# Last tile of each turn in `tile_pass`: gather, weighting and matmul handed over in four parts with their own semaphores

A Trainium2 kernel in raw Bass, reviewed for correctness before it was run.

## The reference

~~~python
import numpy as np
import jax
import jax.numpy as jnp
def _softmax(x, axis=-1):
    return jax.nn.softmax(x, axis=axis)
def _gelu(x):
    return jax.nn.gelu(x, approximate=True)
def _silu(x):
    return jax.nn.silu(x)
def _sigmoid(x):
    return jax.nn.sigmoid(x)
def _layernorm(x, axis=-1, eps=1e-05):
    m = jnp.mean(x, axis=axis, keepdims=True)
    v = jnp.var(x, axis=axis, keepdims=True)
    return (x - m) / jnp.sqrt(v + eps)
def _scatter_add(tgt, idx, src, axis=0):
    return tgt.at[idx].add(src)
def _segment_sum(src, seg, n):
    return jax.ops.segment_sum(src, seg, n)
kernel_name = 'mk_gnn_preln_d4_gnn_r8_3c9b1d'
def setup_inputs(seed: int=0):
    np.random.seed(seed)
    _w = jnp.asarray
    def _rec_inputs():
        import jax
        import jax.numpy as jnp
        _gk = jax.random.key(seed)
        x = -0.0003713 + 1 * jax.random.normal(jax.random.fold_in(_gk, 1), (6250, 128), jnp.float32)
        src = jax.random.randint(jax.random.fold_in(_gk, 2), (100000,), 0, 6250, jnp.int32)
        dst = jax.random.randint(jax.random.fold_in(_gk, 3), (100000,), 0, 6250, jnp.int32)
        _o = jnp.argsort(dst, stable=True)
        src = src[_o]
        dst = dst[_o]
        edge_type_2 = jax.random.randint(jax.random.fold_in(_gk, 12), (100000,), 0, 2, jnp.int32)
        edge_weight1 = jax.random.uniform(jax.random.fold_in(_gk, 13), (100000, 1), jnp.float32, 0.0, 1)
        return (x, src, dst, edge_type_2, edge_weight1)
    x, src, dst, edge_type_2, edge_weight1 = _rec_inputs()
    def _L0_gnn_setup():
        import jax, jax.numpy as jnp
        import numpy as np
        N_NODES = 12500
        N_EDGES = 200000
        NODE_DIM = 128
        HIDDEN = 128
        N_LAYERS = 4
        LN_EPS = 1e-05
        def _layernorm(x, g, b):
            mu = jnp.mean(x, axis=-1, keepdims=True)
            var = jnp.mean(jnp.square(x - mu), axis=-1, keepdims=True)
            return (x - mu) * jax.lax.rsqrt(var + LN_EPS) * g + b
        key = jax.random.key(seed)
        ks = jax.random.split(key, 16)
        s = 1.0 / np.sqrt(HIDDEN)
        inp = {'x': jax.random.normal(ks[0], (N_NODES, NODE_DIM), dtype=jnp.float32), 'edge_index': jax.random.randint(ks[1], (2, N_EDGES), 0, N_NODES, dtype=jnp.int64), 'Wn': jax.random.normal(ks[2], (NODE_DIM, HIDDEN), dtype=jnp.float32) / np.sqrt(NODE_DIM), 'bn': jnp.zeros((HIDDEN,), dtype=jnp.float32), 'WQ': jax.random.normal(ks[3], (N_LAYERS, HIDDEN, HIDDEN), dtype=jnp.float32) * s, 'bQ': jnp.zeros((N_LAYERS, HIDDEN), dtype=jnp.float32), 'WK': jax.random.normal(ks[4], (N_LAYERS, HIDDEN, HIDDEN), dtype=jnp.float32) * s, 'bK': jnp.zeros((N_LAYERS, HIDDEN), dtype=jnp.float32), 'WV': jax.random.normal(ks[5], (N_LAYERS, HIDDEN, HIDDEN), dtype=jnp.float32) * s, 'bV': jnp.zeros((N_LAYERS, HIDDEN), dtype=jnp.float32), 'WO': jax.random.normal(ks[6], (N_LAYERS, HIDDEN, HIDDEN), dtype=jnp.float32) * s, 'bO': jnp.zeros((N_LAYERS, HIDDEN), dtype=jnp.float32), 'ln_g': jnp.ones((N_LAYERS, HIDDEN), dtype=jnp.float32), 'ln_b': jnp.zeros((N_LAYERS, HIDDEN), dtype=jnp.float32), 'Wout': jax.random.normal(ks[7], (HIDDEN, NODE_DIM), dtype=jnp.float32) * s, 'bout': jnp.zeros((NODE_DIM,), dtype=jnp.float32)}
        return inp
    _L0_gnn_all = _L0_gnn_setup()
    _L0_gnn_in = {k: v for k, v in _L0_gnn_all.items() if k in ('Wn', 'bn', 'WQ', 'bQ', 'WK', 'bK', 'WV', 'bV', 'WO', 'bO', 'ln_g', 'ln_b', 'Wout', 'bout')}
    del _L0_gnn_all
    def _L1_gnn_setup():
        import jax, jax.numpy as jnp
        import numpy as np
        N, E, C, H = (12500, 75000, 128, 8)
        D = C // H
        REL_EDGE_TYPE = (1, 0)
        key = jax.random.key(seed)
        ks = jax.random.split(key, 16)
        s = 1.0 / np.sqrt(C)
        sd = 1.0 / np.sqrt(D)
        return {'x': jax.random.normal(ks[0], (N, C), jnp.float32), 'edge_index': jax.random.randint(ks[1], (2, E), 0, N), 'edge_type': jax.random.randint(ks[2], (E,), 0, 2), 'Wk': jax.random.normal(ks[3], (C, C), jnp.float32) * s, 'bk': jnp.zeros((C,), jnp.float32), 'Wq': jax.random.normal(ks[4], (C, C), jnp.float32) * s, 'bq': jnp.zeros((C,), jnp.float32), 'Wv': jax.random.normal(ks[5], (C, C), jnp.float32) * s, 'bv': jnp.zeros((C,), jnp.float32), 'a_rel': jax.random.normal(ks[6], (2, H, D, D), jnp.float32) * sd, 'm_rel': jax.random.normal(ks[7], (2, H, D, D), jnp.float32) * sd, 'p_rel': jnp.ones((2, H), jnp.float32), 'Wa': jax.random.normal(ks[8], (C, C), jnp.float32) * s, 'ba': jnp.zeros((C,), jnp.float32), 'skip': jnp.zeros((), jnp.float32)}
    _L1_gnn_all = _L1_gnn_setup()
    _L1_gnn_in = {k: v for k, v in _L1_gnn_all.items() if k in ('Wk', 'bk', 'Wq', 'bq', 'Wv', 'bv', 'a_rel', 'm_rel', 'p_rel', 'Wa', 'ba', 'skip')}
    del _L1_gnn_all
    def _L2_gnn_setup():
        import jax, jax.numpy as jnp
        import numpy as np
        N_NODES = 12500
        N_EDGES = 78125
        D_FEAT = 128
        OUT_DIM = 128
        key = jax.random.key(seed)
        k1, k2, k3, k4 = jax.random.split(key, 4)
        feature = jax.random.normal(k1, (N_NODES, D_FEAT), dtype=jnp.float32)
        relation_weight = jax.random.uniform(k2, (N_EDGES, 1), dtype=jnp.float32)
        relation_indices = jax.random.randint(k3, (2, N_EDGES), 0, N_NODES, dtype=jnp.int32)
        W = jax.random.normal(k4, (2 * D_FEAT, OUT_DIM), dtype=jnp.float32) * 0.05
        b = jnp.zeros((OUT_DIM,), dtype=jnp.float32)
        return {'feature': feature, 'relation_weight': relation_weight, 'W': W, 'b': b, 'relation_indices': relation_indices}
    _L2_gnn_all = _L2_gnn_setup()
    _L2_gnn_in = {k: v for k, v in _L2_gnn_all.items() if k in ('W', 'b')}
    del _L2_gnn_all
    def _L3_gnn_setup():
        import jax, jax.numpy as jnp
        import numpy as np
        N_NODES = 6250
        N_EDGES = 75000
        IN_CH = 128
        OUT_CH = 128
        key = jax.random.key(seed)
        k1, k2, k3, k4 = jax.random.split(key, 4)
        x = jax.random.normal(k1, (N_NODES, IN_CH), dtype=jnp.float32)
        edge_index = jax.random.randint(k2, (2, N_EDGES), 0, N_NODES, dtype=jnp.int64)
        W = jax.random.normal(k3, (OUT_CH, IN_CH), dtype=jnp.float32) * (1.0 / np.sqrt(IN_CH))
        b = jax.random.normal(k4, (OUT_CH,), dtype=jnp.float32) * 0.01
        return {'x': x, 'edge_index': edge_index, 'W': W, 'b': b}
    _L3_gnn_all = _L3_gnn_setup()
    _L3_gnn_in = {k: v for k, v in _L3_gnn_all.items() if k in ('W', 'b')}
    del _L3_gnn_all
    return {'x': x, 'src': src, 'dst': dst, 'edge_type_2': edge_type_2, 'edge_weight1': edge_weight1, 'L0_gnn_Wn': _L0_gnn_in['Wn'], 'L0_gnn_bn': _L0_gnn_in['bn'], 'L0_gnn_WQ': _L0_gnn_in['WQ'], 'L0_gnn_bQ': _L0_gnn_in['bQ'], 'L0_gnn_WK': _L0_gnn_in['WK'], 'L0_gnn_bK': _L0_gnn_in['bK'], 'L0_gnn_WV': _L0_gnn_in['WV'], 'L0_gnn_bV': _L0_gnn_in['bV'], 'L0_gnn_WO': _L0_gnn_in['WO'], 'L0_gnn_bO': _L0_gnn_in['bO'], 'L0_gnn_ln_g': _L0_gnn_in['ln_g'], 'L0_gnn_ln_b': _L0_gnn_in['ln_b'], 'L0_gnn_Wout': _L0_gnn_in['Wout'], 'L0_gnn_bout': _L0_gnn_in['bout'], 'L1_gnn_Wk': _L1_gnn_in['Wk'], 'L1_gnn_bk': _L1_gnn_in['bk'], 'L1_gnn_Wq': _L1_gnn_in['Wq'], 'L1_gnn_bq': _L1_gnn_in['bq'], 'L1_gnn_Wv': _L1_gnn_in['Wv'], 'L1_gnn_bv': _L1_gnn_in['bv'], 'L1_gnn_a_rel': _L1_gnn_in['a_rel'], 'L1_gnn_m_rel': _L1_gnn_in['m_rel'], 'L1_gnn_p_rel': _L1_gnn_in['p_rel'], 'L1_gnn_Wa': _L1_gnn_in['Wa'], 'L1_gnn_ba': _L1_gnn_in['ba'], 'L1_gnn_skip': _L1_gnn_in['skip'], 'L2_gnn_W': _L2_gnn_in['W'], 'L2_gnn_b': _L2_gnn_in['b'], 'L3_gnn_W': _L3_gnn_in['W'], 'L3_gnn_b': _L3_gnn_in['b']}
def reference(x, src, dst, edge_type_2, edge_weight1, L0_gnn_Wn, L0_gnn_bn, L0_gnn_WQ, L0_gnn_bQ, L0_gnn_WK, L0_gnn_bK, L0_gnn_WV, L0_gnn_bV, L0_gnn_WO, L0_gnn_bO, L0_gnn_ln_g, L0_gnn_ln_b, L0_gnn_Wout, L0_gnn_bout, L1_gnn_Wk, L1_gnn_bk, L1_gnn_Wq, L1_gnn_bq, L1_gnn_Wv, L1_gnn_bv, L1_gnn_a_rel, L1_gnn_m_rel, L1_gnn_p_rel, L1_gnn_Wa, L1_gnn_ba, L1_gnn_skip, L2_gnn_W, L2_gnn_b, L3_gnn_W, L3_gnn_b):
    import jax
    import jax.numpy as jnp
    def _L0_gnn_ref(x, edge_index, Wn, bn, WQ, bQ, WK, bK, WV, bV, WO, bO, ln_g, ln_b, Wout, bout):
        import jax, jax.numpy as jnp
        import numpy as np
        N_NODES = 12500
        N_EDGES = 200000
        NODE_DIM = 128
        HIDDEN = 128
        N_LAYERS = 4
        LN_EPS = 1e-05
        def _layernorm(x, g, b):
            mu = jnp.mean(x, axis=-1, keepdims=True)
            var = jnp.mean(jnp.square(x - mu), axis=-1, keepdims=True)
            return (x - mu) * jax.lax.rsqrt(var + LN_EPS) * g + b
        n = x.shape[0]
        src, dst = (edge_index[0], edge_index[1])
        scale = 1.0 / np.sqrt(HIDDEN)
        h = x @ Wn + bn
        for l in range(N_LAYERS):
            Q = h @ WQ[l] + bQ[l]
            K = h @ WK[l] + bK[l]
            V = h @ WV[l] + bV[l]
            scores = jnp.sum(Q[dst] * K[src], axis=-1) * scale
            seg_max = jax.ops.segment_max(scores, dst, num_segments=n)
            e = jnp.exp(scores - seg_max[dst])
            seg_sum = jax.ops.segment_sum(e, dst, num_segments=n)
            attn = e / seg_sum[dst]
            messages = jax.ops.segment_sum(attn[:, None] * V[src], dst, num_segments=n)
            out = messages @ WO[l] + bO[l]
            h = _layernorm(h + out, ln_g[l], ln_b[l])
        return h @ Wout + bout
    def _L1_gnn_ref(x, edge_index, edge_type, Wk, bk, Wq, bq, Wv, bv, a_rel, m_rel, p_rel, Wa, ba, skip):
        import jax, jax.numpy as jnp
        import numpy as np
        N, E, C, H = (12500, 75000, 128, 8)
        D = C // H
        REL_EDGE_TYPE = (1, 0)
        n = x.shape[0]
        k = (x @ Wk + bk).reshape(n, H, D)
        q = (x @ Wq + bq).reshape(n, H, D)
        v = (x @ Wv + bv).reshape(n, H, D)
        src, dst = (edge_index[0], edge_index[1])
        q_dst = q[dst]
        scale = 1.0 / jnp.sqrt(jnp.asarray(D, x.dtype))
        out = jnp.zeros((n, H, D), x.dtype)
        for r in range(2):
            mask = edge_type == REL_EDGE_TYPE[r]
            k_r = jnp.einsum('nhd,hde->nhe', k, a_rel[r])
            v_r = jnp.einsum('nhd,hde->nhe', v, m_rel[r])
            score = jnp.sum(q_dst * k_r[src], axis=-1) * p_rel[r] * scale
            score = jnp.where(mask[:, None], score, -jnp.inf)
            m = jax.ops.segment_max(score, dst, num_segments=n)
            m = jnp.where(jnp.isfinite(m), m, 0.0)
            e = jnp.where(mask[:, None], jnp.exp(score - m[dst]), 0.0)
            den = jax.ops.segment_sum(e, dst, num_segments=n)
            alpha = e / jnp.where(den[dst] > 0, den[dst], 1.0)
            msg = v_r[src] * alpha[..., None]
            out = out + jax.ops.segment_sum(msg, dst, num_segments=n)
        out = out.reshape(n, C)
        out = jax.nn.gelu(out, approximate=False) @ Wa + ba
        a = jax.nn.sigmoid(skip)
        return a * out + (1.0 - a) * x
    def _L2_gnn_ref(feature, relation_weight, W, b, relation_indices):
        import jax, jax.numpy as jnp
        import numpy as np
        N_NODES = 12500
        N_EDGES = 78125
        D_FEAT = 128
        OUT_DIM = 128
        dst = relation_indices[0]
        src = relation_indices[1]
        n = feature.shape[0]
        feat_n = feature[src] * relation_weight
        seg_sum = jax.ops.segment_sum(feat_n, dst, num_segments=n)
        seg_cnt = jax.ops.segment_sum(jnp.ones((src.shape[0], 1), feat_n.dtype), dst, num_segments=n)
        neigh_mean = seg_sum / jnp.maximum(seg_cnt, 1.0)
        h = jnp.concatenate([feature, neigh_mean], axis=-1)
        return h @ W + b
    def _L3_gnn_ref(x, edge_index, W, b):
        import jax, jax.numpy as jnp
        import numpy as np
        N_NODES = 6250
        N_EDGES = 75000
        IN_CH = 128
        OUT_CH = 128
        row, col = (edge_index[0], edge_index[1])
        n = x.shape[0]
        deg = jax.ops.segment_sum(jnp.ones_like(row, dtype=x.dtype), row, num_segments=n)
        deg_inv_sqrt = jnp.where(deg > 0, jax.lax.rsqrt(jnp.where(deg > 0, deg, 1.0)), 0.0)
        norm = deg_inv_sqrt[row] * deg_inv_sqrt[col]
        msgs = norm[:, None] * x[col]
        agg = jax.ops.segment_sum(msgs, row, num_segments=n)
        return agg @ W.T + b
    edge_index = jnp.stack([src, dst])
    h = jnp.maximum(_layernorm(x, axis=-1), 0.0)
    x = x + _L0_gnn_ref(h, edge_index, L0_gnn_Wn, L0_gnn_bn, L0_gnn_WQ, L0_gnn_bQ, L0_gnn_WK, L0_gnn_bK, L0_gnn_WV, L0_gnn_bV, L0_gnn_WO, L0_gnn_bO, L0_gnn_ln_g, L0_gnn_ln_b, L0_gnn_Wout, L0_gnn_bout)
    h = jnp.maximum(_layernorm(x, axis=-1), 0.0)
    x = x + _L1_gnn_ref(h, edge_index, edge_type_2, L1_gnn_Wk, L1_gnn_bk, L1_gnn_Wq, L1_gnn_bq, L1_gnn_Wv, L1_gnn_bv, L1_gnn_a_rel, L1_gnn_m_rel, L1_gnn_p_rel, L1_gnn_Wa, L1_gnn_ba, L1_gnn_skip)
    h = jnp.maximum(_layernorm(x, axis=-1), 0.0)
    x = x + _L2_gnn_ref(h, edge_weight1, L2_gnn_W, L2_gnn_b, edge_index)
    h = jnp.maximum(_layernorm(x, axis=-1), 0.0)
    x = x + _L3_gnn_ref(h, edge_index, L3_gnn_W, L3_gnn_b)
    return x
_drawn_inputs = setup_inputs
def setup_inputs(seed=0):
    import zlib
    import numpy as np
    out = dict(_drawn_inputs(seed))
    spreads = {'L0_gnn_bn': (0.0, 0.1),
     'L0_gnn_bQ': (0.0, 0.8),
     'L0_gnn_bK': (0.0, 0.8),
     'L0_gnn_bV': (0.0, 0.1),
     'L0_gnn_bO': (0.0, 0.1),
     'L0_gnn_ln_g': (1.0, 0.2),
     'L0_gnn_ln_b': (0.0, 0.1),
     'L0_gnn_bout': (0.0, 0.1),
     'L1_gnn_bk': (0.0, 0.8),
     'L1_gnn_bq': (0.0, 0.8),
     'L1_gnn_bv': (0.0, 0.308),
     'L1_gnn_p_rel': (1.0, 0.6),
     'L1_gnn_ba': (0.0, 0.298),
     'L2_gnn_b': (0.0, 0.1)}
    factors = {'edge_weight1': 3.517,
     'L1_gnn_Wk': 4.636,
     'L1_gnn_Wq': 4.502,
     'L1_gnn_a_rel': 4.501,
     'L3_gnn_b': 8.0}
    for name, (base, spread) in spreads.items():
        noise = np.random.default_rng([zlib.crc32(name.encode()), seed]).standard_normal(out[name].shape)
        drawn = base * np.exp(spread * noise) if base else spread * noise
        out[name] = jnp.asarray(drawn.astype(out[name].dtype))
    for name, factor in factors.items():
        out[name] = (out[name] * factor).astype(out[name].dtype)
    return out
~~~

## The kernel before

This version passed the check below.

Parts that the change does not touch are left out, as marked.

~~~python
from contextlib import ExitStack
import numpy as np
import concourse.bass as bass
from concourse import mybir
F32 = mybir.dt.float32
BF16 = mybir.dt.bfloat16
I32 = mybir.dt.int32
F16 = mybir.dt.float16
ALU = mybir.AluOpType
ACT = mybir.ActivationFunctionType
AX = mybir.AxisListType
RMAX = bass.bass_isa.ReduceOp.max
P = 128
N = 6250
E = 100000
T = -(-N // P)
NPAD = T * P
PAD_ROW = N
LAST = N - (T - 1) * P
CH = 8
NCH = -(-E // (P * 2 * CH)) * 2 * CH
ECOL = NCH + 4 * CH
EFULL = E // NCH
EREST = E - EFULL * NCH
WHOLE = EFULL // 16 * 16
S = 16
LEAST = 8
PAIRS = S // 2
D_HEAD = 16
NSLOT = E + T * LEAST
EPOCH = 512
NEP = -(-NSLOT // (2 * S * EPOCH))
NG = 2 * EPOCH * NEP
PIECE = 16
REC = 4
BIG = float(2.0 ** 100)
DEGCAP = 2000
SCHED = NEP + 2
LEAST_PAIRS = -(-(-(-E // P)) // (2 * S))
RUN = 64
RUNG = 60
RUNC = RUNG * S
RING = 7
SPARE = (NG + RUNG) * P * S
FAR = float(2 ** 20)
# ... lines 46 to 58 left out
def open_stage(nc, ctx, names):
    names = [*dict.fromkeys([*names, "passed"])]
    sems = {n: ctx.enter_context(nc.semaphore(fresh(nc, n))) for n in names}
# ... lines 62 to 69 left out
def buf(nc, ctx, name, shape, dtype=F32):
    return ctx.enter_context(nc.sbuf_tensor(fresh(nc, name), shape, dtype))
def psum(nc, ctx, name, shape, dtype=F32):
    return ctx.enter_context(nc.psum_tensor(fresh(nc, name), shape, dtype))
# ... lines 74 to 199 left out
LEVELS = 40
WORDS = 1024
MAPP = NG * S // WORDS
HALF = float(2.0 ** 98)
# ... lines 204 to 477 left out
def lay_runs(nc, k, runs, list_d):
    with ExitStack() as s:
        m = open_stage(nc, s, ["own", "blank", "taken", "masked", "ready", "stored"] + [f"got{r}" for r in range(RING)])
        got = [m[f"got{r}"] for r in range(RING)]
        run = [buf(nc, s, f"run{r}", [P, RUN * REC]) for r in range(RING)]
        mask = buf(nc, s, "run_mask", [P, T, RUN])
# ... lines 484 to 488 left out
        with nc.Block() as block:
            @block.gpsimd
            def _(pool):
                pool.iota(count[:], [[1, RUN]], base=0, channel_multiplier=0, allow_small_or_imprecise_dtypes=True).then_inc(m["blank"], 1)
                for t in range(T):
                    if t >= RING:
                        pool.wait_ge(m["taken"], t - RING + 1)
                    pool.indirect_dma_start(run[t % RING][:], None, runs.records_d, bass.IndirectOffsetOnAxis(runs.start[:, t:t + 1], 0)
                                            ).then_inc(got[t % RING], 16)
            @block.vector
            def _(dve):
# ... lines 500 to 505 left out
                for t in range(T):
                    column = dve.value_load(runs.column[0:1, t:t + 1], min_val=0, max_val=RUNC)
                    dve.wait_ge(got[t % RING], 16 * (t // RING + 1))
                    own.wait()
                    own(dve.tensor_tensor(laid[:, ds(column, RUN), :], run[t % RING][:].rearrange("p (c r) -> p c r", r=REC),
# ... lines 511 to 526 left out
def place_edges(nc, k, key_f, oh, place, records, ell_d, plan):
    G2 = 2 * CH
    HC = CH // 2
    with ExitStack() as s:
# ... lines 531 to 558 left out
        def at(column):
            return nc.s_assert_within(first + column, 0, ECOL - CH, skip_runtime_bounds_check_because=
                                      "the first column is over zero only where a single step is run")
        with nc.Block() as block:
            @block.vector
            def _(dve):
# ... lines 565 to 573 left out
                PER = CH + 11
# ... lines 575 to 613 left out
            def _(pe):
# ... lines 615 to 617 left out
                def turn_hot(q, c):
                    return pe.transpose(ps_ht[:, c // HC, ds(c % HC * P, P)], oh[q][:, 0:P, c], k.ident_bf[:])
                def spread_keys(c):
                    return pe.matmul(ps_row[:, c, :], k.chsel[:, c, :], partsT[:], start=True, stop=True)
                pe.wait_ge(m["zeroed"], 1)
                pe.wait_ge(m["table_set"], 3)
# ... lines 624 to 675 left out
                    act.copy(hotT[q][:, c:c + 2, :], ps_ht[:, c // HC, ds(c % HC * P, 2 * P)].rearrange("p (c l) -> p c l", c=2)
                             ).then_inc(m["hotT_sb"], 1)
                keys_in(1, 0, first)
                keys_over(1)
                for c in range(0, CH, 2):
                    hot_over(0, c // HC + 1, c)
                with act.Fori(0, steps) as i:
                    for q in range(2):
                        g = i * 2 + (q + 1)
                        for c in range(CH):
                            act.wait_ge(m["added"], i * G2 + (q * CH + c + 1))
                            act.copy(table[(c + 1) % 2][:, 0, :], ps_cnt[:, 0:T]).then_inc(m["snapped"], 1)
                            if c == 0:
                                act.wait_ge(m["ranked"], g)
                                keys_in(g + 1, 1 - q, at(i * G2 + (q + 1) * CH))
                            if c == 2:
                                keys_over(g + 1)
                            if c >= 4:
                                hot_over(1 - q, i * 4 + (q * 2 + 2 + c // 2 - 1), 2 * c - 8)
            @block.gpsimd
            def _(pool):
                pool.wait_ge(m["table_set"], 3)
                for q in range(2):
                    pool.dma_start(k.scrap_d[q], warm[:]).then_inc(scat[q], 16)
                with pool.Fori(0, steps) as i:
                    for q in range(2):
                        pool.wait_ge(m["addressed"], i * 2 + (q + 1))
                        pool.sem_inc(m["passed"], 1)
                        for c in range(CH):
                            pool.indirect_dma_start(ell_d, bass.IndirectOffsetOnAxis(idx[q][:, c:c + 1], 0),
                                                    rec[q][:, c, :], None).then_inc(scat[q], 16)
                ended = pool.value_load(plan[0:1, 1:2], min_val=1, max_val=NCH // G2)
                for q in range(2):
                    pool.wait_ge(scat[q], 16 + ended * CH * 16)
        close_stage(nc, m)
GC = 17
CHUNK = P * GC
CHUNKS = -(-E // CHUNK)
REGION = (CHUNKS + 1) * CHUNK
SC = 16
SW = 80
TURNS = 18
SORT_STEPS = 17
SCOL = NCH + 3 * SC
ROWS2 = 2 * T
KEEP = 13
LIST2 = P + ROWS2 * REGION
LO1 = 2 * P
def list2_buffers(nc, c):
    so = Bag()
    so.store = buf(nc, c, "src_store", [P, 3, SCOL])
    so.hi, so.facts = so.store[:, 0], so.store[:, 1:3]
    so.earlier = buf(nc, c, "sort_earlier", [P, P])
    so.earlier_bf = buf(nc, c, "sort_earlier_bf", [P, P], BF16)
    so.one_bf = buf(nc, c, "sort_one", [P, 1], BF16)
    so.slot_no = buf(nc, c, "sort_slot_no", [P, SW])
    so.keep = buf(nc, c, "sort_keep", [P, KEEP, SC])
    so.lane = buf(nc, c, "sort_lane", [P, 1])
    so.start = buf(nc, c, "sort_start", [ROWS2, 1])
    so.base = buf(nc, c, "sort_base", [ROWS2, 1])
    so.most = buf(nc, c, "sort_most", [ROWS2, 1])
    so.idx = buf(nc, c, "sort_idx", [ROWS2, 1], I32)
    so.stretch = buf(nc, c, "sort_stretch", [ROWS2, SW])
    so.list_d = nc.dram_tensor("list_out_d", [LIST2, 1], F32, kind="Internal").ap()
    so.regions_d = so.list_d[P:LIST2].rearrange("(q x) r -> q (x r)", q=ROWS2)
    return so
def list2_setup(nc, k, so):
    with ExitStack() as s:
        m = open_stage(nc, s, ["own", "made", "blanked"])
        ki = buf(nc, s, "src_i", [P, ECOL], I32)
        hi = buf(nc, s, "src_hi_i", [P, ECOL], I32)
        lo = buf(nc, s, "src_lo", [P, ECOL])
        blank = buf(nc, s, "list_blank", [ROWS2, 2 * CHUNK])
# ... lines 749 to 787 left out
def place_rest(nc, k, so, sched, chunks):
    with ExitStack() as s:
# ... lines 790 to 829 left out
        def within(value, most):
            return nc.s_assert_within(value, 0, most, skip_runtime_bounds_check_because=
                                      "the first one is over zero only where a single step is run")
        m = open_stage(nc, s, ["own", "set", "blanked", "hot", "counted", "addressed", "scattered", "passed"])
# ... lines 834 to 842 left out
        with nc.Block() as block:
            @block.vector
            def _(dve):
# ... lines 846 to 848 left out
                PER = 7
# ... lines 850 to 869 left out
                    dve.wait_ge(m["scattered"], i * 32 + 32)
                    dve.tensor_copy(idx[:, 0:1], place[:]).then_inc(m["addressed"], 1)
                    dve.tensor_scalar(idx[:, 1:2], place[:], float(T * REGION), None, ALU.add).then_inc(m["addressed"], 1)
                    dve.tensor_copy(rec[:], so.facts[:, :, ds(col, 1)].rearrange("p r a -> p (r a)")).then_inc(m["addressed"], 1)
            @block.tensor
            def _(pe):
                with pe.Fori(0, steps) as i:
                    pe.wait_ge(m["hot"], i + 1)
                    pe.matmul(counts[:, 0, 0:T], so.earlier[:], hot[:], start=True, stop=True)
                    pe.matmul(counts[:, 1, 0:T], k.ones[:], hot[:], start=True, stop=True).then_inc(m["counted"], 1)
            @block.sync
            def _(sp):
                sp.wait_ge(m["set"], 1)
                sp.sem_inc(m["passed"], 1)
                with sp.Fori(0, blanks) as i:
                    sp.dma_start(so.regions_d[:, ds(within(blank_at + i, CHUNKS) * CHUNK, CHUNK)], blank[:]).then_inc(m["blanked"], 16)
                    sp.wait_ge(m["blanked"], i * 16 + 16)
                    sp.sem_inc(m["passed"], 1)
                sp.sem_inc(m["set"], 1)
            @block.gpsimd
            def _(pool):
                pool.dma_start(so.list_d[0:P], so.lane[:]).then_inc(m["scattered"], 32)
                pool.wait_ge(m["scattered"], 32)
                pool.wait_ge(m["set"], 2)
                with pool.Fori(0, steps) as i:
                    pool.wait_ge(m["addressed"], i * 3 + 3)
                    pool.sem_inc(m["passed"], 1)
                    for r in range(2):
                        pool.indirect_dma_start(so.list_d, bass.IndirectOffsetOnAxis(idx[:, r:r + 1], 0), rec[:, r:r + 1], None
                                                ).then_inc(m["scattered"], 16)
                ended = pool.value_load(plan[0:1, 1:2], min_val=1, max_val=NCH)
                pool.wait_ge(m["scattered"], ended * 32 + 32)
        close_stage(nc, m)
def tile_pass(nc, k, mode, table_d, regions_d, chunks):
    with ExitStack() as s:
        m = open_stage(nc, s, ["own", "zeroed", "hot", "weighted", "summed", "taken", "got0", "got1", "passed", "halves",
                               "unpacked"] + [f"listed{g}" for g in range(NGT)])
        listed = [m[f"listed{g}"] for g in range(NGT)]
        got = [m["got0"], m["got1"]]
        packed = buf(nc, s, "tile_packed", [P, 2, T, GC])
        meta = buf(nc, s, "tile_meta", [P, T, GC], I32)
        halves = buf(nc, s, "tile_halves", [P, 2, T, GC], I32)
        lane_no = buf(nc, s, "tile_lane_no", [P, T, GC])
        rows = [buf(nc, s, f"tile_rows{q}", [P, GC, P + 1]) for q in range(2)]
        wide = [buf(nc, s, f"tile_wide{q}", [P, GC, P + 1]) for q in range(2)] if mode == "weigh" else rows
        iota_p = buf(nc, s, "iota_p", [P, P])
        spare = k.acc[:].rearrange("p t w -> p (t w)")[:, T * (P + 1):T * (P + 1) + 2 * GC * P].rearrange("p (q c j) -> p q c j", c=GC, j=P)
        total = psum(nc, s, "tile_sums", [P, 2, 512], F32)
        order = psum(nc, s, "tile_order", [P, P], F32)
        turns = nc.values_load(chunks[0:1, 0:1], min_val=1, max_val=CHUNKS)
        with nc.Block() as block:
            @block.gpsimd
            def _(pool):
                pool.iota(iota_p[:], [[1, P]], base=1, channel_multiplier=0, allow_small_or_imprecise_dtypes=True).then_inc(m["zeroed"], 1)
            @block.vector
            def _(dve):
                dve.wait_ge(m["zeroed"], 1)
                dve.tensor_copy(order[:], iota_p[:])
                dve.memset(k.sums, 0.0)
                for q in range(2):
                    dve.memset(wide[q][:, :, P:P + 1], 1.0)
        with nc.Fori(0, turns) as e:
            with nc.Block() as block:
                @block.sync
                def _(sp):
                    for g in range(NGT):
                        for r in range(2):
                            sp.dma_start(packed[:, r, g * GT:(g + 1) * GT, :],
                                         regions_d[r * T + g * GT:r * T + (g + 1) * GT, ds(e * CHUNK, CHUNK)].rearrange("t (p c) -> p t c", c=GC)
                                         ).then_inc(listed[g], 16)
                @block.gpsimd
                def _(pool):
                    for t in range(T):
                        q = t % 2
                        if t % GT == 0:
                            pool.wait_ge(m["unpacked"], t // GT + 1)
                        if t >= 2:
                            pool.wait_ge(m["summed" if mode == "sum" else "weighted"], t - 1)
                        for c in range(GC):
                            pool.indirect_dma_start(rows[q][:, c, 0:P], None, table_d, bass.IndirectOffsetOnAxis(meta[:, t, c:c + 1], 0)
                                                    ).then_inc(got[q], 16)
                @block.vector
                def _(dve):
                    own = Steps(dve, m["own"])
                    def add(t):
                        dve.wait_ge(m["summed"], t + 1)
                        own(dve.tensor_tensor(k.sums[:, t, :], k.sums[:, t, :], total[:, t % 2, 0:P + 1], ALU.add))
                        own.wait()
                        dve.sem_inc(m["taken"], 1)
                    def unpack(g):
                        ts = slice(g * GT, (g + 1) * GT)
                        dve.wait_ge(listed[g], 32)
                        dve.tensor_copy(halves[:, 0, ts], packed[:, 0, ts]).then_inc(m["halves"], 1)
                        dve.wait_ge(m["halves"], 3 * g + 1)
                        dve.tensor_scalar(halves[:, 1, ts], halves[:, 0, ts], 8, None, ALU.arith_shift_right).then_inc(m["halves"], 1)
                        dve.tensor_scalar(halves[:, 0, ts], halves[:, 0, ts], LO1 - 1, None, ALU.bitwise_and).then_inc(m["halves"], 1)
                        dve.wait_ge(m["halves"], 3 * g + 3)
                        dve.tensor_scalar(meta[:, ts], halves[:, 1, ts], float(PAD_ROW), None, ALU.add).then_inc(m["unpacked"], 1)
                        own(dve.tensor_copy(lane_no[:, ts], halves[:, 0, ts]))
                    for g in range(NGT):
                        unpack(g)
                    own.wait()
                    for t in range(T):
                        q = t % 2
                        if t >= 2:
                            add(t - 2)
                        dve.tensor_tensor(spare[:, q], order[:].unsqueeze(1).to_broadcast([P, GC, P]),
                                          lane_no[:, t, :].unsqueeze(2).to_broadcast([P, GC, P]), ALU.is_equal).then_inc(m["hot"], 1)
                    add(T - 2)
                    add(T - 1)
                if mode == "weigh":
                    @block.scalar
                    def _(act):
                        for t in range(T):
                            q = t % 2
                            if t % GT == 0:
                                act.wait_ge(listed[t // GT], 32)
                            if t >= 2:
                                act.wait_ge(m["summed"], t - 1)
                            act.wait_ge(got[q], (t // 2 + 1) * GC * 16)
                            for c in range(GC):
                                ins = act.activation(wide[q][:, c, 0:P], rows[q][:, c, 0:P], ACT.Copy, scale=packed[:, 1, t, c:c + 1])
                            ins.then_inc(m["weighted"], 1)
                @block.tensor
                def _(pe):
                    for t in range(T):
                        q = t % 2
                        pe.wait_ge(m["hot"], t + 1)
                        if t >= 2:
                            pe.wait_ge(m["taken"], t - 1)
                        if mode == "weigh":
                            pe.wait_ge(m["weighted"], t + 1)
                        else:
                            pe.wait_ge(got[q], (t // 2 + 1) * GC * 16)
                        for c in range(GC):
                            mm = pe.matmul(total[:, q, 0:P + 1], spare[:, q, c, :], wide[q][:, c, :], start=(c == 0), stop=(c == GC - 1))
                        mm.then_inc(m["summed"], 1)
            close_stage(nc, m)
def edge_pass(nc, k, mode, table_d, table_rows, width, list_d, words_d, resets_d, sched, fetch=None, sort=None, room=None):
    B = PAIRS
    R = 1 if mode == "attend" else 16
    HW = 8 * (D_HEAD + 1)
    W = {"attend": P + 1, "heads": R * (D_HEAD + 1)}[mode]
    gw = {"attend": P + 1, "heads": 2 * P}[mode]
    ends = "summed" if mode == "attend" else "block_summed"
    with ExitStack() as s:
        m = open_stage(nc, s, ["own", "listed0", "listed1", "read0", "read1", "scored", "powered", "weighted", "routed", "summed",
                               "block_summed", "sum_taken", "passed", "dve_passed", "pe_passed", "fetched", "sorted", "totals", "before",
                               "spread", "placed", "evicted", "scattered"]
                       + [f"got{q}{b}" for q in range(2) for b in range(B)])
        listed, read = [m["listed0"], m["listed1"]], [m["read0"], m["read1"]]
        got = [[m[f"got{q}{b}"] for b in range(B)] for q in range(2)]
        meta = [buf(nc, s, f"meta{q}", [P, S, REC], I32) for q in range(2)]
        words = [buf(nc, s, f"words{q}", [1, 2], I32) for q in range(2)]
        resets = [buf(nc, s, f"resets{q}", [P, S + 2]) for q in range(2)]
        number = 1 if mode == "heads" else 0
        facts = [meta[q][:].bitcast(F32) for q in range(2)]
        rows = [buf(nc, s, f"rows{q}", [P, S, gw]) for q in range(2)]
        WS = S // 2 if mode == "heads" else S
        HS = S // 2
        wide = buf(nc, s, "weighted_rows", [P, WS, W])
        if mode == "heads":
            once = buf(nc, s, "once_weighted", [P, S, 8, D_HEAD + 1])
            relation = buf(nc, s, "relation_no", [P, 2])
            of_relation = [buf(nc, s, f"of_relation{q}", [P, S, 2]) for q in range(2)]
            masks = buf(nc, s, "masks", [P, S, 2])
            kept = buf(nc, s, "kept", [P, W])
        if mode == "attend":
            prod = buf(nc, s, "prod", [P, S, gw])
        else:
            prod = room[:].rearrange("p r c -> p (r c)")[:, 0:S * P].rearrange("p (s c) -> p s c", c=P)
        score = buf(nc, s, "neg_score", [P, S, 1 if mode == "attend" else 8])
        RS = R * (S + 2)
# ... lines 1043 to 1068 left out
        WG = 2 if mode == "heads" else B
        PER = {"attend": S + 8, "heads": S + 15}[mode]
        epochs = nc.values_load(sched[0:1, NEP:NEP + 1], min_val=1, max_val=NEP)
        def within(value, most):
            return nc.s_assert_within(value, 0, most, skip_runtime_bounds_check_because=
                                      "the words are made on the chip from tiles under T, at most two steps in a group")
        def step_of(loaded, j):
            return (loaded[j // PAIRS] >> ((6 if j < PAIRS else 0) + 2 * (j % PAIRS))) & 3
        with nc.Block() as block:
            @block.vector
# ... lines 1079 to 1094 left out
        with nc.Fori(0, epochs) as e:
# ... lines 1096 to 1105 left out
            with nc.Block() as block:
                @block.sync
                def _(sp):
                    def body(i, sorting):
                        for q in range(2):
                            g = e * (2 * EPOCH) + (i * 2 + q)
                            sp.wait_ge(read[q], i * 2 + 2)
                            sp.dma_start(meta[q][:].rearrange("p s r -> p (s r)"),
                                         list_d[ds(g, 1)].rearrange("a p r -> (a p) r")).then_inc(listed[q], 16)
                            sp.dma_start(words[q][:], words_d[ds(g, 1), :]).then_inc(listed[q], 16)
                            sp.dma_start(resets[q][:, 1:S + 1], resets_d[ds(g, 1), :].rearrange("a s -> (a s)").partition_broadcast(P)
                                         ).then_inc(listed[q], 16)
                    turns(sp, body)
                @block.gpsimd
                def _(pool):
                    def body(i, sorting):
                        for q in range(2):
                            pool.wait_ge(listed[q], i * 48 + 48)
                            if mode == "attend":
                                pool.wait_ge(m["weighted"], (i * 2 + (q + 1)) * WG)
                                pool.sem_inc(m["passed"], 1)
                            for j in range(S):
                                if mode == "heads" and j % HS == 0:
                                    pool.wait_ge(m["weighted"], (i * 2 + q) * WG + (j // HS + 1))
                                    pool.sem_inc(m["passed"], 1)
                                pool.indirect_dma_start(rows[q][:, j, 0:width], None, table_d,
                                                        bass.IndirectOffsetOnAxis(meta[q][:, j, number:number + 1], 0)
                                                        ).then_inc(got[q][j // 2], 16)
                                if sorting and (q, j) == (1, 3):
                                    pool.wait_ge(m["evicted"], i + 1)
                                    pool.sem_inc(m["passed"], 1)
# ... lines 1137 to 1144 left out
                def _(pe):
                    def clear(q):
                        for c in range(3):
                            mm = pe.matmul(total[:, q, c, 0:W], k.ident_bf[:], nothing[:], start=True, stop=True, skip_group_check=True)
                        return mm
                    pe.wait_ge(m["scored"], 1)
                    clear(0)
# ... lines 1152 to 1167 left out
                    def body(i, sorting):
                        for q in range(2):
                            if sorting:
                                (count_earlier, place)[q](i)
                            pe.wait_ge(listed[q], i * 48 + 48)
                            pe.sem_inc(m["pe_passed"], 1)
                            loaded = [pe.value_load(words[q][0:1, w:w + 1], min_val=0, max_val=64 * 4 ** PAIRS - 1) for w in range(2)]
# ... lines 1175 to 1177 left out
                            for j in range(S):
                                if j % 2 == 0:
                                    if mode == "heads":
                                        pe.wait_ge(m["routed"], (i * 2 + q) * B + (j // 2 + 1))
                                    else:
                                        pe.wait_ge(m["weighted"], (i * 2 + (q + 2)) * B + (j // 2 + 1))
                                part = pe.snap(within(step_of(loaded, j), 2))
                                mm = pe.matmul(total[:, q, ds(part, 1), 0:W].rearrange("p a w -> p (a w)"), k.ident[:], wide[:, j % WS, :],
                                               start=False, stop=True, skip_group_check=True)
                                if mode == "heads" and j % 2 == 1:
                                    mm.then_inc(m["block_summed"], 1)
                            if mode == "attend":
# ... lines 1190 to 1192 left out
                def _(act):
                    if fetch is not None:
                        fetch_layer(act, m, k, *fetch)
                    def body(i, sorting):
                        for q in range(2):
# ... lines 1198 to 1200 left out
                            if mode == "attend":
                                act.wait_ge(m["powered"], g1)
                                act.wait_ge(m["summed"], g1 + 1)
                                for j in range(S):
                                    ins = act.activation(wide[:, j, :], rows[q][:, j, :], ACT.Copy, scale=power[q][:, 0, j + 1:j + 2])
                                    if j % 2 == 1:
                                        ins.then_inc(m["weighted"], 1)
                            if mode == "heads":
                                for j in range(S):
                                    if j % HS == 0:
                                        act.wait_ge(m["weighted"], (i * 2 + (q + 2)) * WG + (j // HS + 1))
                                    if j % 2 == 0:
                                        act.wait_ge(m["block_summed"], (i * 2 + q) * B + (j // 2 + 2))
                                    for r in range(2):
                                        ins = act.activation(wide[:, j % WS, r * HW:(r + 1) * HW],
                                                             once[:, j].rearrange("p h d -> p (h d)"), ACT.Copy,
                                                             scale=of_relation[q][:, j, r:r + 1])
                                    if j % 2 == 1:
                                        ins.then_inc(m["routed"], 1)
                    turns(act, body)
                @block.vector
                def _(dve):
# ... lines 1223 to 1236 left out
                    def first_tile(word):
                        return dve.snap(within(word & 63, T))
                    dve.nop().then_inc(read[0], 2)
                    dve.nop().then_inc(read[1], 2)
# ... lines 1241 to 1245 left out
                    dve.sem_inc(m["summed"], 1)
                    dve.sem_inc(m["weighted"], 2 * WG)
                    if mode == "heads":
                        dve.sem_inc(m["block_summed"], B // 2)
# ... lines 1250 to 1294 left out
                    def body(i, sorting):
                        for q in range(2):
                            own = Steps(dve, m["own"], i * (2 * PER + 1) + q * PER)
                            if q == 0:
                                sown = Steps(dve, m["sorted"], i * SORT_STEPS)
                            dve.wait_ge(listed[q], i * 48 + 48)
                            dve.sem_inc(m["dve_passed"], 1)
                            loaded = [dve.value_load(words[q][0:1, w:w + 1], min_val=0, max_val=64 * 4 ** PAIRS - 1) for w in range(2)]
                            tile = first_tile(loaded[0])
                            if q == 0:
                                late = first_tile(dve.value_load(late_word[0:1, 0:1], min_val=0, max_val=64 * 4 ** PAIRS - 1))
                            if mode == "heads":
                                own(dve.tensor_tensor(of_relation[q][:], facts[q][:, :, 3:4].to_broadcast([P, S, 2]),
                                                      relation[:].unsqueeze(1).to_broadcast([P, S, 2]), ALU.is_equal))
                                own(dve.tensor_copy(breaks, resets[q][:].unsqueeze(1).to_broadcast([P, R, S + 2])))
                            for j in range(S):
                                if j % 2 == 0:
                                    dve.wait_ge(got[q][j // 2], i * 32 + 32)
                                w = gw if mode == "attend" else P
                                asked = k.q[:, ds(within(tile + step_of(loaded, j), T - 1), 1), 0:w].rearrange("p a w -> p (a w)")
# ... lines 1315 to 1317 left out
                                else:
                                    own(dve.tensor_tensor(prod[:, j, :], rows[q][:, j, 0:w], asked, ALU.mult))
                                if sorting and j % 2 == 1:
                                    sort_step(sown, i, layer * ((TURNS - 1) * SC) + i * SC, q * B + j // 2)
                            if mode == "heads":
# ... lines 1323 to 1351 left out
                            else:
                                dve.wait_ge(m["summed"], i * 2 + (q + 2))
                            add_sums(own, 1 - q, late if q == 0 else before)
                            before = tile
                            if mode == "heads":
# ... lines 1357 to 1362 left out
                                for js in (slice(0, HS), slice(HS, S)):
                                    dve.tensor_tensor(once[:, js, :, 0:D_HEAD],
                                                      rows[q][:, js, P:2 * P].rearrange("p s (h d) -> p s h d", d=D_HEAD),
                                                      both[:, js].unsqueeze(3).to_broadcast([P, HS, 8, D_HEAD]), ALU.mult
                                                      ).then_inc(m["weighted"], 1)
                            assert own.n == PER + q, (own.n, PER)
                        assert not sorting or sown.n == SORT_STEPS, sown.n
# ... lines 1370 to 1376 left out
                    dve.sem_inc(m["dve_passed"], 1)
                    late = first_tile(dve.value_load(late_word[0:1, 0:1], min_val=0, max_val=64 * 4 ** PAIRS - 1))
                    add_sums(own, 1, late)
            if fetch is not None:
                nc.sync.wait_ge(m["fetched"], 16 * FETCHED[fetch[2]])
            close_stage(nc, m)
GT = 7
NGT = T // GT
EPS = 1e-5
# ... lines 1386 to 1410 left out
SPLIT = 5
# ... lines 1412 to 1525 left out
def norm_act(k, relu_to):
    def part(act, m, b, g):
# ... lines 1528 to 1530 left out
        for j in range(GT):
            ins = act.activation(relu_to(b)[:, j, :], b.t1[:, j, :], ACT.Relu, bias=b.nb[:, j:j + 1], scale=b.rstd[:, j:j + 1])
        ins.then_inc(m["from_act"], 1)
    return part
NORM = 1 + 2 * GT + 2
# ... lines 1536 to 1547 left out
def load_weights(nc, k, pairs):
    with ExitStack() as s:
        m = open_stage(nc, s, ["loaded"])
        with nc.Block() as block:
            @block.sync
            def _(sp):
                for out, src in pairs:
                    sp.dma_start(out, src).then_inc(m["loaded"], 16)
                sp.wait_ge(m["loaded"], 16 * len(pairs))
        close_stage(nc, m)
def row(v, l=None):
# ... lines 1559 to 1654 left out
GB = 4
FETCHED = {False: 10, True: 8}
NGB = -(-T // GB)
# ... lines 1658 to 1705 left out
def layer_turn(nc, k, last):
    made = ["WV"] if last else ["WV", "WQ", "WK"]
    W2 = P if last else P + 1
    with ExitStack() as s:
# ... lines 1710 to 1737 left out
        with nc.Block() as block:
# ... lines 1739 to 1802 left out
            def _(act):
                def weigh(g):
                    if g >= 2:
                        act.wait_ge(m["turned_ps"], g - 1)
                    for j, t in enumerate(group_tiles(g)):
                        ins = act.activation(a[g % 2][:, j, :], k.acc[:, t, 0:P], ACT.Copy, scale=share[:, t:t + 1])
                    ins.then_inc(m["weighed"], 1)
                act.activation(early[:], k.eps[:], ACT.Sqrt)
                act.wait_ge(m["shares"], 1)
                weigh(0)
                for i in range(NGB + 4):
# ... lines 1814 to 1826 left out
                    if 0 <= i - 2 < NGB:
# ... lines 1828 to 1831 left out
                        for j, t in enumerate(group_tiles(g)):
                            ins = act.activation(z[g % 2][:, j, :], sum_ps[g % 2][:, j, :], ACT.Identity, bias=nb[g % 2][:, j:j + 1],
                                                 scale=rstd[g % 2][:, j:j + 1])
                        ins.then_inc(m["normed"], 1)
                    if 0 <= i - 3 < NGB:
                        g = i - 3
# ... lines 1838 to 1843 left out
            def _(dve):
# ... lines 1845 to 1869 left out
                for i in range(NGB + 4):
# ... lines 1871 to 1879 left out
                    if 0 <= i - 1 < NGB:
# ... lines 1881 to 1886 left out
                        for j in range(n):
                            ins = dve.bn_aggr(mv[g % 2][:, j, :], stats[:, j, :])
                            if j < n - 1:
                                own(ins)
                        ins.then_inc(m["stat"], 1)
                        if g == 0:
                            next_weights()
# ... lines 1894 to 1928 left out
def norm_rows(nc, k, rows_d, table_d):
    with ExitStack() as s:
# ... lines 1931 to 1940 left out
        with nc.Block() as block:
# ... lines 1942 to 1950 left out
            def _(dve):
                own = Steps(dve, m["own"])
                for i in range(NGT + 1):
                    if i < NGT:
# ... lines 1955 to 1959 left out
                        for j in range(GT):
                            ins = dve.bn_aggr(mv[g][:, j, :], stats[g][:, j, :])
                            if j < GT - 1:
                                own(ins)
                        ins.then_inc(m["stat"], 1)
                    if i >= 1:
                        g = i - 1
# ... lines 1967 to 1971 left out
            def _(act):
                act.activation(early[:], k.eps[:], ACT.Sqrt)
                for i in range(NGT + 1):
# ... lines 1975 to 1978 left out
                    if i >= 1:
                        g = i - 1
                        act.wait_ge(m["scale"], g + 1)
                        for j in range(GT):
                            ins = act.activation(k.q[:, g * GT + j, 0:P], k.x[:, g * GT + j, :], ACT.Relu, bias=nb[g][:, j:j + 1],
                                                 scale=rstd[g][:, j:j + 1])
                        ins.then_inc(m["normed"], 1)
        close_stage(nc, m)
def heads_weights(nc, k, I):
# ... lines 1988 to 2056 left out
KVB = 4
# ... lines 2058 to 2286 left out
def gnn_kernel(nc, I, out_d):
    with ExitStack() as c:
        k = Bag()
        dram = lambda n, shape, dt=F32: nc.dram_tensor(n, shape, dt, kind="Internal").ap()
# ... lines 2291 to 2295 left out
        L = Bag()
# ... lines 2297 to 2413 left out
INPUTS = ["x", "src", "dst", "edge_type_2", "edge_weight1"] + [f"L0_gnn_{n}" for n in (
# ... lines 2415 to 2417 left out
def kernel(**inputs):
# ... lines 2419 to 2422 left out
    for name in INPUTS:
# ... lines 2424 to 2426 left out
        handles[name] = nc.dram_tensor(f"in_{name}", a.shape, mybir.dt.from_np(a.dtype), kind="ExternalInput").ap()
    out = nc.dram_tensor("out_rows", [N, P], F32, kind="ExternalOutput").ap()
# ... lines 2429 to 2431 left out
~~~

## The change

In `tile_pass`, the last of the 49 tiles has no later tile to hide its gathers behind, so the engines downstream wait until all 17 gathers have landed. The change cuts that tile's 17 columns into parts of 6, 5, 4 and 2 through `PARTS` and gives each part's gathers a semaphore of its own. In "weigh" mode ScalarE scales one part as soon as it lands and signals TensorE through `late_weighted`. In "sum" mode TensorE waits on the parts directly, so the tail of each turn overlaps with the gathers still in flight.

~~~diff
--- before.py
+++ after.py
@@ -708,8 +708,9 @@
                 for q in range(2):
                     pool.wait_ge(scat[q], 16 + ended * CH * 16)
         close_stage(nc, m)
 GC = 17
+PARTS = (0, 6, 11, 15, 17)
 CHUNK = P * GC
 CHUNKS = -(-E // CHUNK)
 REGION = (CHUNKS + 1) * CHUNK
 SC = 16
@@ -902,10 +903,14 @@
         close_stage(nc, m)
 def tile_pass(nc, k, mode, table_d, regions_d, chunks):
     with ExitStack() as s:
         m = open_stage(nc, s, ["own", "zeroed", "hot", "weighted", "summed", "taken", "got0", "got1", "passed", "halves",
-                               "unpacked"] + [f"listed{g}" for g in range(NGT)])
+                               "unpacked"] + [f"listed{g}" for g in range(NGT)] + ["late_weighted"]
+                       + [f"late{p}" for p in range(len(PARTS) - 1)])
         listed = [m[f"listed{g}"] for g in range(NGT)]
+        late = [m[f"late{p}"] for p in range(len(PARTS) - 1)]
+        def part_of(c):
+            return sum(c >= c0 for c0 in PARTS[1:])
         got = [m["got0"], m["got1"]]
         packed = buf(nc, s, "tile_packed", [P, 2, T, GC])
         meta = buf(nc, s, "tile_meta", [P, T, GC], I32)
         halves = buf(nc, s, "tile_halves", [P, 2, T, GC], I32)
@@ -946,9 +951,9 @@
                         if t >= 2:
                             pool.wait_ge(m["summed" if mode == "sum" else "weighted"], t - 1)
                         for c in range(GC):
                             pool.indirect_dma_start(rows[q][:, c, 0:P], None, table_d, bass.IndirectOffsetOnAxis(meta[:, t, c:c + 1], 0)
-                                                    ).then_inc(got[q], 16)
+                                                    ).then_inc(got[q] if t < T - 1 else late[part_of(c)], 16)
                 @block.vector
                 def _(dve):
                     own = Steps(dve, m["own"])
                     def add(t):
@@ -985,24 +990,34 @@
                             if t % GT == 0:
                                 act.wait_ge(listed[t // GT], 32)
                             if t >= 2:
                                 act.wait_ge(m["summed"], t - 1)
-                            act.wait_ge(got[q], (t // 2 + 1) * GC * 16)
+                            if t < T - 1:
+                                act.wait_ge(got[q], (t // 2 + 1) * GC * 16)
                             for c in range(GC):
+                                if t == T - 1 and c in PARTS:
+                                    act.wait_ge(late[part_of(c)], 16 * (PARTS[part_of(c) + 1] - c))
                                 ins = act.activation(wide[q][:, c, 0:P], rows[q][:, c, 0:P], ACT.Copy, scale=packed[:, 1, t, c:c + 1])
-                            ins.then_inc(m["weighted"], 1)
+                                if t == T - 1 and c + 1 in PARTS:
+                                    ins.then_inc(m["late_weighted"], 1)
+                            if t < T - 1:
+                                ins.then_inc(m["weighted"], 1)
                 @block.tensor
                 def _(pe):
                     for t in range(T):
                         q = t % 2
                         pe.wait_ge(m["hot"], t + 1)
                         if t >= 2:
                             pe.wait_ge(m["taken"], t - 1)
-                        if mode == "weigh":
+                        if t < T - 1 and mode == "weigh":
                             pe.wait_ge(m["weighted"], t + 1)
-                        else:
+                        elif t < T - 1:
                             pe.wait_ge(got[q], (t // 2 + 1) * GC * 16)
                         for c in range(GC):
+                            if t == T - 1 and c in PARTS and mode == "weigh":
+                                pe.wait_ge(m["late_weighted"], part_of(c) + 1)
+                            elif t == T - 1 and c in PARTS:
+                                pe.wait_ge(late[part_of(c)], 16 * (PARTS[part_of(c) + 1] - c))
                             mm = pe.matmul(total[:, q, 0:P + 1], spare[:, q, c, :], wide[q][:, c, :], start=(c == 0), stop=(c == GC - 1))
                         mm.then_inc(m["summed"], 1)
             close_stage(nc, m)
 def edge_pass(nc, k, mode, table_d, table_rows, width, list_d, words_d, resets_d, sched, fetch=None, sort=None, room=None):
~~~

## The check

The check is the build for the chip, then a run in the instruction-level simulator with its race detector on. The run must end, and the outputs must be finite and agree with the reference within bounds. The ways it can end:

A. it passes
B. a data race: two accesses to the same memory (SBUF, PSUM or DRAM) that nothing orders, a PSUM bank conflict among them
C. a semaphore race: a wait that different increments can meet, or an increment or clear that is not ordered with a wait and can change what the wait sees
D. deadlock or hang: instructions wait on each other for ever, whether the build finds the cycle, the simulator stops, or the run times out
E. NaN or inf turns up in an output or on the way
F. wrong values: finite, but they differ from the reference by more than the check allows
G. a read of memory that was never written or still holds another tile's data, or an access out of bounds
H. the build refuses the kernel: no space, an operand or instruction that the hardware rules do not allow, or a check of the builder such as low-precision accumulation
I. the chip stops the program with an error

## The review, before the run

**Constants.** `T` = 49, so the special tile is t = 48 with q = 0. `GC` = 17 and `PARTS` = (0, 6, 11, 15, 17). `part_of` maps c 0–5 to 0, 6–10 to 1, 11–14 to 2 and 15–16 to 3. It never reaches 4, so `late` (four semaphores) is never indexed past its end.

**Gather counts.** For t = 48 the Pool sends its increments to `late[part_of(c)]`, giving totals of 96, 80, 64 and 32. The waits sit at c = 0, 6, 11 and 15, with value `16 * (PARTS[part_of(c) + 1] - c)` = 96, 80, 64 and 32. Each wait asks for the whole total of its semaphore, so no subset of DMA completions can meet it. This matches the Trainium skill's DMA page, where only the full count means that the data has landed.

**`got`.** Tiles 0, 2, …, 46 give `got[0]` 24·272 = 6528, and the t = 46 wait asks for 24·272. Tiles 1, …, 47 give `got[1]` the same total, and the t = 47 wait asks for it. No increment is left without a waiter at the end of the block.

**`weighted`.** It now counts 48 instead of 49. The Pool asks for at most t − 1 = 47. TensorE asks for t + 1 only when t < 48, so at most 48. No remaining wait needs 49.

**`late_weighted`.** ScalarE increments where `c + 1 in PARTS`, at c = 5, 10, 14 and 16. TensorE waits for 1, 2, 3 and 4 at c = 0, 6, 11 and 15. One increment on the last activation of a part covers the earlier ones, just as the old single `weighted` increment covered 17. No instruction receives two `then_inc` calls.

**Reuse of `rows[0]`.** In weigh mode the Pool waits for `weighted` ≥ 47, so ScalarE has finished reading tile 46. In sum mode it waits for `summed` ≥ 47, so TensorE has finished tile 46.

**Reuse of `wide[0]`.** ScalarE still waits for `summed` ≥ 47 before rewriting it. The ones in column P are never overwritten, because gathers and activations both write `0:P`.

**Partial overlap, the new hazard.** While part 0 is read, later parts of the same buffer are still being written. Reads of column c span elements [129c, 129c+129). Writes of another column c' start at 129c' and cover 128. The byte ranges are disjoint, and `edge_pass` already overlaps `rows` and `wide` this way.

**Other operands at t = 48.** `packed[:, 1, t]` is ordered by the `listed[6]` wait taken at t = 42. `spare[:, 0]` is ordered by `hot` ≥ 49.

**PSUM.** The group for tile 48 keeps `start=(c == 0)` and `stop=(c == GC - 1)`; the pauses between parts put no other matmul in its bank. `taken` ≥ 47 means that VectorE has read tile 46 from `total[:, 0]`. VectorE's `add(47)` reads `total[:, 1]`, a separate 2 KiB bank. `summed` still reaches 49.

**Deadlock.** The Pool at 48 needs only tile 46 finished. ScalarE needs the gathers and `summed` 47. TensorE needs ScalarE or the gathers, plus `add(46)`, which VectorE runs before building hot tile 48. There is no cycle.

**Trips of `Fori`.** The new names are in `m`, so `close_stage(nc, m)` at the end of each turn should treat them like the others. Every late gather is awaited by ScalarE or TensorE before the block ends. In sum mode `late_weighted` stays unused, as `weighted` already did.

**Build.** Five extra semaphores bring this stage to 23, below `edge_pass`, which opens more. There is no new buffer and no new instruction form.

**Numerics.** The operands and accumulation order are unchanged.

**Least trust.** The hand-over of the wait from `got` and `weighted` to the `late` semaphores at t = 48, together with a `close_stage` whose body is not shown. The counts close in both modes.

A 0.93, B 0.02, C 0.02, D 0.01, E 0.002, F 0.005, G 0.003, H 0.008, I 0.002

Forecast: A

## The result

The version passed the check. It also gave the right result on a Trainium2 chip.

## Which parts matter

Each of these was run through the same check:

- the change without its part at lines 950 to 950 (from `).then_inc(got[q], 16)`) of the kernel before: deadlocked ("DeadlockException: Deadlock detected! / simulate(): machine quiescent with 53 timeline(s) still parked — deadlock: /   core 0 I-17476: parked on SemWait { wait: SyncWait { sync_type: semaphore, id: 118, ant_name: Some("summed_14460"), wait_mode: sem_ge_imm, wait_value: Some(49), wait_reg: None }, receive_overhead_ns: 7 }")
- the change without its part at lines 989 to 992 (from `act.wait_ge(got[q], (t // 2 + 1) * GC * 16)`) of the kernel before: deadlocked ("DeadlockException: Deadlock detected! / simulate(): machine quiescent with 53 timeline(s) still parked — deadlock: /   core 0 I-17476: parked on SemWait { wait: SyncWait { sync_type: semaphore, id: 118, ant_name: Some("summed_14460"), wait_mode: sem_ge_imm, wait_value: Some(49), wait_reg: None }, receive_overhead_ns: 7 }")
- the change without its part at lines 1000 to 1005 (from `if mode == "weigh":`) of the kernel before: deadlocked ("DeadlockException: Deadlock detected! / simulate(): machine quiescent with 41 timeline(s) still parked — deadlock: /   core 0 I-17476: parked on SemWait { wait: SyncWait { sync_type: semaphore, id: 118, ant_name: Some("summed_14460"), wait_mode: sem_ge_imm, wait_value: Some(49), wait_reg: None }, receive_overhead_ns: 7 }")

## Why

**What the change has to keep right.** It moves the hand-over of tile t = T − 1 = 48 from `got[q]` and `weighted` to `late[0..3]` and `late_weighted`. Producer and consumers must move together. The three runs with a part left out each break one side of that pairing.

**Producer side.** `.then_inc(got[q] if t < T - 1 else late[part_of(c)], 16)` gives `late` totals of 96, 80, 64 and 32. With the old increment back, `late` never rises. In "weigh" mode ScalarE's wait at t = 48, c = 0 (`late[0]` ≥ 96) cannot be met, so `late_weighted` stays 0 and TensorE stops at its c = 0. VectorE, past its tile loop, stops in `add(T - 1)`, which waits for `summed` ≥ 49. That last wait is the one the tool printed. In "sum" mode TensorE itself would stop on `late[0]`.

**ScalarE side.** With its old lines back, ScalarE at t = 48 waits for `got[0]` ≥ (48 // 2 + 1)·17·16 = 6800. Tiles 0, 2, …, 46 supply only 24·272 = 6528, and it would never raise `late_weighted` either. This block exists only in "weigh" mode, so that deadlock lies in a "weigh" call.

**TensorE side.** With its old lines back, TensorE at t = 48 waits for `weighted` ≥ 49 in "weigh" mode, but the changed ScalarE raises it only for t < 48, to 48. In "sum" mode it would wait for `got[0]` ≥ 6800 against 6528. VectorE again ends up waiting for `summed` ≥ 49. None of these three is a cycle: each is a wait whose increments have moved elsewhere.

**Why four semaphores.** All 17 gathers can be in flight together. Each wait asks for `16 * (PARTS[part_of(c) + 1] - c)` at a part's first column, which is that semaphore's whole total, so no gather outside the part can help meet it. One shared semaphore with waits at 96, 176, 240 and 272 could be satisfied at 96 by increments from later gathers while one of the first six had not landed. The Trainium skill's page on DMA bandwidth and descriptors describes this for two DMAs sharing a semaphore. That variant was not run.

**Reading one part while another lands.** `rows` and `wide` have a pitch of P + 1 = 129 per column. Gathers and activations write `0:P`, so column c's read of 129 elements never meets column c + 1's write, which starts at 129(c + 1). The column of ones is left intact. In "sum" mode `wide` is `rows`, and the same arithmetic covers it.

**Reuse of the buffers.** At t = 48 the Pool waits for `t - 1` = 47 on `summed` or `weighted`, so tile 46 has been read out of `rows[0]`. ScalarE keeps its `summed` ≥ 47 before rewriting `wide[0]`. TensorE keeps `taken` ≥ 47 before its `start` matmul overwrites `total[:, 0]`.

**Signal per part.** ScalarE increments where `c + 1 in PARTS` (c = 5, 10, 14, 16). TensorE waits for `part_of(c) + 1` at c = 0, 6, 11, 15. Testing `c in PARTS` on the ScalarE side would put the first increment on column 0, before columns 1–5 were scaled (not run).

**Not settled.** No left-out run is shown to stop in a "sum" call; its counts rest on the passing run and the arithmetic. `close_stage` is left out of the listing. The waits carry no term in `e`, as the old ones on `got` did not, so later turns rely on it treating the new names like the old. No timing is shown, so the gain is unknown.

## On a chip

The simulator pass leaves open whether partly landed gathers are consumed safely under real DMA timing, and this version also gave the right result on a Trainium2 chip. That ordering rests on the Trainium skill's page on DMA bandwidth and descriptors, where only the full completion count means that the data has landed, and on the code, whose waits each ask for a semaphore's whole total. Nothing shown says how much time the split saves.

## The review in hindsight

The forecast was right. The deciding step was totalling the semaphores of the hand-over at t = 48 in both modes. "No increment is left without a waiter" for `got`, and "No remaining wait needs 49" for `weighted`, are two of the counts that the left-out runs disturb; the run with the old increment back also leaves the `late` totals at 0. With ScalarE's old lines back, a wait for 6800 meets 6528. With TensorE's old lines back, a "weigh" wait for 49 meets 48.

Naming the hand-over at t = 48 as the place of least trust was also borne out, since every part left out produced a deadlock there. The review noted that each `late` wait asks for the whole total, which a semaphore per part allows and one running count over all 17 gathers would not. No real flaw shows. Its remark on `close_stage` was rightly left as a dependence on lines it could not read.

## What to carry to other kernels

When one trip of a loop is moved to new semaphores, total the old and the new ones for that trip on every engine and in every mode. A consumer left on the old count waits for an increment that has moved, and the visible symptom may be a wait further down the chain, as `summed` ≥ 49 was here. When gathers in flight together are to be consumed in parts, give each part its own semaphore and wait for its full total, because increments of one DMA can fill a count meant for another.
